# A change to a kernel

A Trainium2 kernel in raw Bass. Each change is traced through the code before it is run; then its result is given, and at the end why.

## The inputs

The reference program's inputs, by name, type and shape:

~~~text
x: float32 [1250, 512]
src: int32 [20000]
dst: int32 [20000]
L0_gnn_W_self: float32 [512, 512]
L0_gnn_W_neigh: float32 [512, 512]
L0_gnn_b: float32 [512]
L0_mix_w_qkv: float32 [512, 1536]
L0_mix_w_proj: float32 [512, 512]
L0_mix_b_proj: float32 [512]
L0_ffn_w_gate: float32 [1408, 512]
L0_ffn_w_up: float32 [1408, 512]
L0_ffn_w_down: float32 [512, 1408]
~~~

## The kernel

This version passes the check below. Parts that the changes do not touch are left out, as marked.

~~~python
from contextlib import ExitStack
import concourse.bass as bass
from concourse import mybir
F32 = mybir.dt.float32
F32R = mybir.dt.float32r
F16 = mybir.dt.float16
I32 = mybir.dt.int32
ALU = mybir.AluOpType
ACT = mybir.ActivationFunctionType
AX_X = mybir.AxisListType.X
P = 128
N = 1250
D = 512
KC = D // P
NT = (N + P - 1) // P
ROWS = [min(P, N - i * P) for i in range(NT)]
CHUNKS = [(0, 512), (512, 1024), (1024, N)]
CH = len(CHUNKS)
TILES_PER_CHUNK = 512 // P
HEAD = 64
EDGES = 20000
COLS = 2
UK = 125
UNIT = COLS * UK
RING = 4
UNITS = EDGES // UNIT
SRC_W = NT * P
FFN = 1408
FT = FFN // P
UNITS_W = 3 * FT
LN_EPS = 1e-5
Q_EPS = 1e-5
Z_EPS = 1e-6
NORM_EPS = 1e-12
SLOPE = 0.01
BIG = 999.0
PASSES = [(0, 0), (0, 1), (1, 0)]
def gnn_mix_ffn_kernel(nc, x, src, dst, W_self, W_neigh, b, w_qkv, w_proj, b_proj, w_gate, w_up, w_down, out):
    ctx = ExitStack()
    with ctx:
        arena = 16512
        def at(name, shape, dt, offset):
            return nc.alloc_sbuf_tensor_at(name, shape, dt, offset=arena + offset)
        def sem(name):
            return ctx.enter_context(nc.semaphore(name))
        x_sb = at("x_sb", [P, NT, D], F32, 0)
        XT = 20480
        xnT = [at("xnT_h", [P, KC, N], F32R, XT), at("xnT_l", [P, KC, N], F32R, XT + 20000)]
        wdT = [[None] * FT, [None] * FT]
        WB = 60544
        raw_w = at("raw_w", [P, 2, KC, D], F32, WB)
        WS = WB + 16384
# ... lines 53 to 55 left out
        pn = [at("pn_h", [P, NT, D], F32R, R1), at("pn_l", [P, NT, D], F32R, R1 + 20480)]
# ... lines 57 to 61 left out
        zero16 = at("zero16", [P, 512], F16, WS + 6656)
        dst_hot = at("dst_hot", [P, RING * COLS, P], F16, WS + 7680)
        cnt_sb = at("cnt_sb", [P, SRC_W], F32, WS + 9728)
        cnt = [at("cnt_h", [P, NT, P], F32R, WS + 16384), at("cnt_l", [P, NT, P], F32R, WS + 21504)]
        hT = [at("hT_h", [P, FT, N], F32R, WB), at("hT_l", [P, FT, N], F32R, WB + 55008)]
        WT = WB + 2 * 55008
        C0 = R2 + 20480
        guT = [[at(f"guT_{'hl'[q]}{s}", [P, KC, P], F32R, WT + 4096 * s + 2048 * q) for q in (0, 1)] for s in range(4)]
        first_at = [[WB + 10240, WB + 12288], [WB + 14336, C0 + 6144]]
        guT0 = [[at(f"guT0_{'hl'[q]}{s}", [P, KC, P], F32R, first_at[s][q]) for q in (0, 1)] for s in (0, 1)]
        for j in range(FT):
            base = XT + 4096 * j if j < 9 else WT + 4096 * (j - 9)
            for q in (0, 1):
                wdT[q][j] = at(f"wdT_{'hl'[q]}{j}", [P, D], F32R, base + 2048 * q)
        ex = at("ex", [P, 2, D], F32, C0)
        vx = at("vx", [P, 2, KC, P + 2], F32, C0 + 4096)
        kvb = at("kvb", [P, KC, P + 2], F32, C0 + 4096)
        xn = at("xn", [P, 2, D], F32, C0 + 8256)
        kf = at("kf", [P, 2, D], F32, C0 + 12352)
# ... lines 81 to 84 left out
        q_f = at("q_f", [P, 2, KC, P], F32, C1)
        edge = at("edge", [P, 2, COLS, UNITS], F32, C1 + 4096)
        ident = at("ident", [P, P], F32, C1 + 5376)
# ... lines 88 to 92 left out
        col = at("col", [P, 16], F32, small + 256)
        scal = at("scal", [P, 2, 3, KC], F32, small + 320)
        rdeg = at("rdeg", [P, NT], F32, small + 416)
# ... lines 96 to 110 left out
        ps = ctx.enter_context(nc.psum_tensor("ps", [P, 8, 512], F32))
# ... lines 112 to 139 left out
        mix_done, mix_added = sem("mix_done"), sem("mix_added")
        p_done, ph_ready, p_ready = sem("p_done"), sem("ph_ready"), sem("p_ready")
        s_done, s_ready = sem("s_done"), sem("s_ready")
# ... lines 143 to 146 left out
        a_copied, deg_ready = sem("a_copied"), sem("deg_ready")
        at_done, ah_ready, a_ready = sem("at_done"), sem("ah_ready"), sem("a_ready")
        msg_done, g_read, h_ready, ss_ready, nrm_ready = (sem("msg_done"), sem("g_read"), sem("h_ready"),
                                                         sem("ss_ready"), sem("nrm_ready"))
        st2_ready, sd2_ready, xn2_ready = sem("st2_ready"), sem("sd2_ready"), sem("xn2_ready")
        t2_done, t2h_ready, xn2T_ready = sem("t2_done"), sem("t2h_ready"), sem("xn2T_ready")
        f_in = [sem(f"f_in{s}") for s in range(3)]
        qa_ready, q_ready = sem("qa_ready"), sem("q_ready")
        ft_done, fh_ready, fw_ready = sem("ft_done"), sem("fh_ready"), sem("fw_ready")
        gu_done, silu_ready, hid_ready, hh_ready, hl_ready = (sem("gu_done"), sem("silu_ready"), sem("hid_ready"),
                                                             sem("hh_ready"), sem("hl_ready"))
        ffn1_done = sem("ffn1_done")
        down_done, y_final = sem("down_done"), sem("y_final")
        out_done = sem("out_done")
        dve_step, act_step, pool_step = sem("dve_step"), sem("act_step"), sem("pool_step")
        X_LOADS = [(0, 2), (2, 6), (6, NT - 1), (NT - 1, NT)]
        STAT_GROUPS = [(0, 2), (2, 6), (6, NT)]
        K_, V_, Q_, PROJ_, NEIGH_, SELF_ = range(6)
        W_BLOCKS = [w_qkv[:, D:2 * D], w_qkv[:, 2 * D:3 * D], w_qkv[:, 0:D], w_proj, W_neigh, W_self]
        def w_of(block, q):
            return w_hl[block % 3][q]
        T_BANK, K_BANK, V_BANK, ACC_BANK = 0, 2, 4, 6
        ATT_BANK = 4
        A_BANK, MSG_BANK, AT_BANK = 5, 2, 3
        PE_GU = 2
        def cols(i):
            return slice(i * P, i * P + ROWS[i])
        def counts_ps(width):
            return ps[:, A_BANK:A_BANK + 3, :].rearrange("p b n -> p (b n)")[:, 0:width]
        DEG = N
        AT_GROUPS = [(0, 4), (4, 8), (8, NT)]
        def head_rows(i, width):
            bank = ATT_BANK + 2 * (i % 2)
            return ps[0:ROWS[i], bank:bank + 2, :].rearrange("p b (h n) -> p (b h) n", h=2)[:, :, 0:width]
        def ffn_weight(u):
            if u < 2 * FT:
                w = (w_gate, w_up)[u % 2]
                return w[(u // 2) * P:(u // 2 + 1) * P, :].rearrange("p (k n) -> p k n", k=KC)
            j = u - 2 * FT
            return w_down.rearrange("(c p) f -> p c f", p=P)[:, :, j * P:(j + 1) * P]
        def gu_T(u, q):
            return guT0[u][q] if u < 2 else guT[u % 4][q]
        def ffn_weight_T(u, q):
            if u < 2 * FT:
                return gu_T(u, q)[:, :, :]
            return wdT[q][u - 2 * FT][:, :].rearrange("p (c n) -> p c n", c=KC)
        ATT_LAG, YT_LAG = 5, 7
        MIX_LAG = CH * KC
        def unit_of(i, offset):
            return nc.s_assert_within(i + offset, 0, UNITS - 1, skip_runtime_bounds_check_because=
                                      "a window's first unit is at least 0 and its last at most the last unit")
        def ring_slot(i):
            return nc.s_assert_within((i & (RING - 1)) * COLS, 0, (RING - 1) * COLS, skip_runtime_bounds_check_because=
                                      "the lowest bits of a step count number the ring's units")
        DOWN_A = 6
        LEAD = 2
        block = ctx.enter_context(nc.Block())
        @block.sync
        def _(sp):
            def load_x(g):
                i0, i1 = X_LOADS[g]
                if i1 < NT:
                    sp.dma_start(x_sb[:, i0:i1, :], x[i0 * P:i1 * P, :].rearrange("(i p) n -> p i n", p=P)
                                 ).then_inc(x_in[g], 16)
                else:
                    sp.dma_start(x_sb[0:ROWS[-1], i0, :], x[i0 * P:N, :]).then_inc(x_in[g], 16)
            def load_w(blk):
                sp.dma_start(raw_w[:, blk % 2], W_BLOCKS[blk].rearrange("(k p) n -> p k n", p=P)
                             ).then_inc(raw_in[blk % 2], 16)
            load_x(0)
            load_w(K_)
            load_w(V_)
            for g in range(1, len(X_LOADS)):
                load_x(g)
            sp.dma_start(bp_bc[:, :], b_proj.partition_broadcast(P)).then_inc(bias_in, 16)
            sp.dma_start(b_bc[:, :], b.partition_broadcast(P)).then_inc(bias_in, 16)
            sp.dma_start(edge_i[:, 0, :], src.rearrange("(m e) -> m e", e=UNIT)).then_inc(edge_in, 16)
            sp.dma_start(edge_i[:, 1, :], dst.rearrange("(m e) -> m e", e=UNIT)).then_inc(edge_in, 16)
            for blk in range(2, 6):
                if blk == 2:
                    sp.wait_ge(wk_ready, 1)
                else:
                    sp.wait_ge(w_ready, blk - 2)
                load_w(blk)
            sp.wait_ge(s_done, NT)
            for u in range(UNITS_W):
                if u >= 3:
                    sp.wait_ge(q_ready, u - 2)
                sp.dma_start(raw_f[:, u % 3], ffn_weight(u)).then_inc(f_in[u % 3], 16)
            for i in range(NT):
                sp.wait_ge(y_final, i + 1)
                sp.dma_start(out[i * P:i * P + ROWS[i], :], x_sb[0:ROWS[i], i, :]).then_inc(out_done, 16)
            sp.wait_ge(out_done, 16 * NT)
        @block.gpsimd
        def _(pool):
            steps = [0]
            def step(ins):
                steps[0] += 1
                ins.then_inc(pool_step, 1)
                pool.wait_ge(pool_step, steps[0])
            step(pool.iota(ident[:, :], pattern=[[1, P]], base=0, channel_multiplier=-1,
                           allow_small_or_imprecise_dtypes=True))
            pool.tensor_scalar(ident[:, :], ident[:, :], 0.0, None, ALU.is_equal).then_inc(consts, 1)
            pool.memset(vx[:, :, :, P:P + 2], 1.0).then_inc(consts, 1)
            step(pool.iota(prefix[:, :], pattern=[[1, NT + 1]], base=0, channel_multiplier=-1,
                           allow_small_or_imprecise_dtypes=True))
            pool.tensor_scalar(prefix[:, :], prefix[:, :], 0.0, None, ALU.is_gt).then_inc(consts, 1)
            pool.iota(thr[:, :], pattern=[[0, 1]], base=0, channel_multiplier=P,
                      allow_small_or_imprecise_dtypes=True).then_inc(consts, 1)
            pool.iota(unit_m[:, 0, :], pattern=[[1, UNITS]], base=-int(BIG), channel_multiplier=0,
                      allow_small_or_imprecise_dtypes=True).then_inc(consts, 1)
            pool.iota(unit_m[:, 1, :], pattern=[[1, UNITS]], base=1, channel_multiplier=0,
                      allow_small_or_imprecise_dtypes=True).then_inc(consts, 1)
            def w_low(blk):
                pool.wait_ge(wh_ready, blk + 1)
                pool.tensor_tensor(w_of(blk, 1)[:, :, :], raw_w[:, blk % 2], w_of(blk, 0)[:, :, :].bitcast(F32),
                                   ALU.subtract).then_inc(w_ready, 1)
            w_low(V_)
            w_low(Q_)
            pool.wait_ge(bias_in, 32)
            for i in range(NT):
                pool.wait_ge(xn_ready, i + 1)
                pool.tensor_tensor(x_sb[0:ROWS[i], i, :], x_sb[0:ROWS[i], i, :], bp_bc[0:ROWS[i], :],
                                   ALU.add).then_inc(xb_ready, 1)
            pool.wait_ge(acc_done, NT)
            pool.memset(kvb[:, :, :], 0.0).then_inc(kv_zero, 1)
            w_low(PROJ_)
            w_low(NEIGH_)
            w_low(SELF_)
            pool.wait_ge(w_used, 4)
            pool.iota(iota[:, :], pattern=[[1, SRC_W]], base=0, channel_multiplier=0,
                      allow_small_or_imprecise_dtypes=True).then_inc(gnn_const, 1)
            pool.memset(zero16[:, :], 0.0).then_inc(gnn_const, 1)
            pool.wait_ge(w_ready, SELF_)
            pool.memset(src_hot[:, :, N:SRC_W], 1.0).then_inc(gnn_const, 1)
            def quant_diff(u):
                pool.wait_ge(qa_ready, u + 1)
                if u >= 2:
                    pool.wait_ge(ft_done, u - 1)
                pool.tensor_tensor(q_f[:, u % 2], q_f[:, u % 2], raw_f[:, u % 3], ALU.subtract).then_inc(q_ready, 1)
            for u in range(LEAD):
                quant_diff(u)
            for j in range(FT):
                for c, (c0, c1) in enumerate(CHUNKS):
                    if c < 2:
                        quant_diff(2 * j + c + LEAD)
                    g = j * CH + c
                    pool.wait_ge(hh_ready, g + 1)
                    pool.tensor_tensor(hT[1][:, j, c0:c1], act_f[g % 3][:, 0:c1 - c0],
                                       hT[0][:, j, c0:c1].bitcast(F32), ALU.subtract).then_inc(hl_ready, 1)
            for u in range(2 * FT + LEAD, UNITS_W):
                quant_diff(u)
        @block.scalar
        def _(act):
            def w_high(blk):
                act.wait_ge(raw_in[blk % 2], 16 * (blk // 2 + 1))
                if blk >= 3:
                    act.wait_ge(w_used, blk - 2)
                act.activation(w_of(blk, 0)[:, :, :], raw_w[:, blk % 2], ACT.Copy).then_inc(wh_ready, 1)
            def std(g):
                i0, i1 = STAT_GROUPS[g]
                act.wait_ge(stat_done, g + 1)
                act.activation(rstd[:, i0:i1], mv[:, i0:i1, 1], ACT.Sqrt, bias=eps_c[:, 0:1]).then_inc(std_done, 1)
            def high_T(i, done, dest, ready):
                act.wait_ge(done, i + 1)
                act.activation(dest[0][:, :, cols(i)], ps[:, T_BANK + i % 2, :].rearrange(
                    "p (k n) -> p k n", k=KC)[:, :, 0:ROWS[i]], ACT.Copy).then_inc(ready, 1)
# ... lines 314 to 358 left out
            for i in range(NT):
                r = ROWS[i]
                act.wait_ge(p_done, i + 1)
                act.activation(pn[0][0:r, i, :], ps[0:r, V_BANK + i % 2, :], ACT.Copy).then_inc(ph_ready, 1)
            def counts_copy(d):
                act.wait_ge(a_done, d + 1)
                if d >= 1:
                    act.wait_ge(at_done, 3 * d)
                    act.wait_ge(deg_ready, d)
                act.activation(cnt_sb[:, 0:DEG + 1], counts_ps(DEG + 1), ACT.Copy).then_inc(a_copied, 1)
            def counts_high(d):
                for n, (b0, b1) in enumerate(AT_GROUPS):
                    act.wait_ge(at_done, 3 * d + n + 1)
                    act.activation(cnt[0][:, b0:b1, :], ps[:, AT_BANK + (3 * d + n) % 2, 0:(b1 - b0) * P].rearrange(
                        "p (k n) -> p k n", k=b1 - b0), ACT.Copy).then_inc(ah_ready, 1)
            def norm_parts(d):
                r = ROWS[d]
                act.wait_ge(h_ready, d + 1)
                act.activation(ps[0:r, MSG_BANK, :], kf[0:r, d % 2], ACT.Square, accum_out=col[0:r, d % 2:d % 2 + 1]
                               ).then_inc(act_step, 1)
                act.wait_ge(act_step, d + 1)
                act.activation(col[0:r, 2 + d % 2:3 + d % 2], col[0:r, d % 2:d % 2 + 1], ACT.Sqrt).then_inc(ss_ready, 1)
                act.wait_ge(st2_ready, d + 1)
                act.activation(col[0:r, 4 + d % 2:5 + d % 2], mv2[0:r, d % 2, 1:2], ACT.Sqrt, bias=eps_c[0:r, 0:1]
                               ).then_inc(sd2_ready, 1)
            for s in range(NT + 1):
                if s < NT:
                    counts_copy(s)
                if s >= 3:
                    high_T(s - 3, t2_done, xnT, t2h_ready)
                if s >= 2:
                    norm_parts(s - 2)
                if s < NT:
                    counts_high(s)
            def weight_high(u):
                act.wait_ge(ft_done, u + 1)
                if u < 2 * FT and u >= 6:
                    act.wait_ge(gu_done, 2 * CH * ((u - 4) // 2) + 2 * CH)
                if u == 2 * FT:
                    act.wait_ge(ffn1_done, 1)
                act.activation(ffn_weight_T(u, 0), ps[:, T_BANK + u % 2, :].rearrange("p (k n) -> p k n", k=KC),
                               ACT.Copy).then_inc(fh_ready, 1)
            high_T(NT - 2, t2_done, xnT, t2h_ready)
            for u in range(LEAD):
                weight_high(u)
            norm_parts(NT - 1)
            for j in range(FT):
                for c, (c0, c1) in enumerate(CHUNKS):
                    if j == 0 and c == 2:
                        high_T(NT - 1, t2_done, xnT, t2h_ready)
                    g = j * CH + c
                    w = c1 - c0
                    act.wait_ge(gu_done, 2 * g + 1)
                    if g >= 3:
                        act.wait_ge(hl_ready, g - 2)
                    act.activation(act_f[g % 3][:, 0:w], ps[:, PE_GU + c, 0:w], ACT.Silu).then_inc(silu_ready, 1)
                    act.wait_ge(hid_ready, g + 1)
                    act.activation(hT[0][:, j, c0:c1], act_f[g % 3][:, 0:w], ACT.Copy).then_inc(hh_ready, 1)
                    if c < 2 and 2 * j + c + LEAD < 2 * FT:
                        weight_high(2 * j + c + LEAD)
            for u in range(2 * FT, UNITS_W):
                weight_high(u)
        @block.vector
        def _(dve):
            steps = [0]
            def step(ins):
                steps[0] += 1
                ins.then_inc(dve_step, 1)
                dve.wait_ge(dve_step, steps[0])
# ... lines 428 to 438 left out
            def one_over_std(g):
                i0, i1 = STAT_GROUPS[g]
                dve.wait_ge(std_done, g + 1)
                step(dve.reciprocal(rstd[:, i0:i1], rstd[:, i0:i1]))
# ... lines 443 to 456 left out
            def low_T(i, high_done, dest, ready):
                dve.wait_ge(high_done, i + 1)
                dve.tensor_tensor(dest[1][:, :, cols(i)], ps[:, T_BANK + i % 2, :].rearrange(
                    "p (k n) -> p k n", k=KC)[:, :, 0:ROWS[i]], dest[0][:, :, cols(i)].bitcast(F32),
                    ALU.subtract).then_inc(ready, 1)
# ... lines 462 to 560 left out
            def hot_rows(d):
                first = dve.value_load(wreg[0:1, 0, d:d + 1], min_val=0, max_val=UNITS * NT)
                last = dve.value_load(wreg[0:1, 0, d + 1:d + 2], min_val=1, max_val=UNITS * NT)
                offset = dve.value_load(wreg[0:1, 1, d:d + 1], min_val=-UNITS * NT, max_val=UNITS)
                with dve.Fori(first, last) as i:
                    m = unit_of(i, offset)
                    slot = ring_slot(i)
                    dve.wait_ge(hot_free, i + 1)
                    dve.tensor_tensor(dst_hot[0:UK, bass.ds(slot, COLS), :],
                                      iota[0:UK, d * P:(d + 1) * P].unsqueeze(1).to_broadcast([UK, COLS, P]),
                                      edge[0:UK, 1, :, bass.ds(m, 1)].to_broadcast([UK, COLS, P]), ALU.is_equal)
                    for k in range(COLS):
                        last_ = dve.tensor_scalar(src_hot[0:UK, bass.ds(slot + k, 1), 0:N], iota[0:UK, 0:N],
                                                  edge[0:UK, 0, k, bass.ds(m, 1)], None, ALU.is_equal)
                    last_.then_inc(hot_ready, 1)
            def degree(d):
                dve.wait_ge(a_copied, d + 1)
                step(dve.tensor_scalar(col[:, 6:7], cnt_sb[:, DEG:DEG + 1], 1.0, None, ALU.max))
                dve.reciprocal(rdeg[:, d:d + 1], col[:, 6:7]).then_inc(deg_ready, 1)
            def counts_low(d):
                for n, (b0, b1) in enumerate(AT_GROUPS):
                    dve.wait_ge(ah_ready, 3 * d + n + 1)
                    dve.tensor_tensor(cnt[1][:, b0:b1, :], ps[:, AT_BANK + (3 * d + n) % 2, 0:(b1 - b0) * P].rearrange(
                        "p (k n) -> p k n", k=b1 - b0), cnt[0][:, b0:b1, :].bitcast(F32),
                        ALU.subtract).then_inc(a_ready, 1)
            def node_update(d):
                r = ROWS[d]
                s = d % 2
                dve.wait_ge(msg_done, d + 1)
                dve.wait_ge(deg_ready, d + 1)
                step(dve.scalar_tensor_tensor(out=kf[0:r, s], in0=ps[0:r, MSG_BANK, :], scalar=rdeg[0:r, d:d + 1],
                                              in1=self_sb[0:r, d, :], op0=ALU.mult, op1=ALU.add))
                dve.scalar_tensor_tensor(out=kf[0:r, s], in0=kf[0:r, s], scalar=SLOPE, in1=kf[0:r, s],
                                         op0=ALU.mult, op1=ALU.max).then_inc(h_ready, 1)
                dve.wait_ge(h_ready, d + 1)
                dve.wait_ge(ss_ready, d + 1)
                step(dve.tensor_scalar(col[0:r, 8:9], col[0:r, 2 + s:3 + s], NORM_EPS, None, ALU.max))
                step(dve.reciprocal(col[0:r, 9:10], col[0:r, 8:9]))
                step(dve.scalar_tensor_tensor(out=x_sb[0:r, d, :], in0=kf[0:r, s], scalar=col[0:r, 9:10],
                                              in1=x_sb[0:r, d, :], op0=ALU.mult, op1=ALU.add))
                step(dve.bn_stats(stats[0:r, s, :], x_sb[0:r, d, :]))
                dve.bn_aggr(mv2[0:r, s, :], stats[0:r, s, :]).then_inc(st2_ready, 1)
                dve.wait_ge(st2_ready, d + 1)
                dve.wait_ge(sd2_ready, d + 1)
                step(dve.reciprocal(col[0:r, 10:11], col[0:r, 4 + s:5 + s]))
                if d >= 2:
                    dve.wait_ge(t2_done, d - 1)
                dve.tensor_scalar(xn[0:r, s], x_sb[0:r, d, :], mv2[0:r, s, 0:1], col[0:r, 10:11],
                                  ALU.subtract, ALU.mult).then_inc(xn2_ready, 1)
            def quantize(u):
                s = u % 3
                m = u % 2
                dve.wait_ge(f_in[s], 16 * (u // 3 + 1))
                step(dve.tensor_reduce(scal[:, m, 0, :], raw_f[:, s], AX_X, ALU.add, apply_absolute_value=True))
                step(dve.tensor_scalar(scal[:, m, 0, :], scal[:, m, 0, :], 1.0 / P, Q_EPS, ALU.mult, ALU.add))
                dve.tensor_scalar(scal[:, m, 1, :], scal[:, m, 0, :], 0.5, None, ALU.mult)
                step(dve.tensor_scalar(scal[:, m, 2, :], scal[:, m, 0, :], -0.5, None, ALU.mult))
                if u >= 2:
                    dve.wait_ge(ft_done, u - 1)
                for c in range(KC):
                    dve.tensor_scalar(q_f[:, m, c, :], raw_f[:, s, c, :], scal[:, m, 1, c:c + 1],
                                      scal[:, m, 0, c:c + 1], ALU.is_gt, ALU.mult)
                for c in range(KC):
                    last = dve.tensor_scalar(raw_f[:, s, c, :], raw_f[:, s, c, :], scal[:, m, 2, c:c + 1],
                                             scal[:, m, 0, c:c + 1], ALU.is_lt, ALU.mult)
                last.then_inc(qa_ready, 1)
            def weight_low(u):
                dve.wait_ge(fh_ready, u + 1)
                dve.tensor_tensor(ffn_weight_T(u, 1), ps[:, T_BANK + u % 2, :].rearrange("p (k n) -> p k n", k=KC),
                                  ffn_weight_T(u, 0).bitcast(F32), ALU.subtract).then_inc(fw_ready, 1)
            for s in range(NT + 1):
                if s < NT:
                    hot_rows(s)
                if s >= 3:
                    low_T(s - 3, t2h_ready, xnT, xn2T_ready)
                if s >= NT - 1:
                    quantize(s - NT + 1)
                if s >= 2:
                    node_update(s - 2)
                if s < NT:
                    degree(s)
                    counts_low(s)
            low_T(NT - 2, t2h_ready, xnT, xn2T_ready)
            for u in range(LEAD):
                weight_low(u)
            node_update(NT - 1)
            for u in range(LEAD, 2 * LEAD):
                quantize(u)
            for j in range(FT):
                for c, (c0, c1) in enumerate(CHUNKS):
                    if j == 0 and c == 2:
                        low_T(NT - 1, t2h_ready, xnT, xn2T_ready)
                    g = j * CH + c
                    w = c1 - c0
                    dve.wait_ge(gu_done, 2 * g + 2)
                    dve.wait_ge(silu_ready, g + 1)
                    dve.tensor_tensor(act_f[g % 3][:, 0:w], ps[:, PE_GU + CH + c, 0:w], act_f[g % 3][:, 0:w],
                                      ALU.mult).then_inc(hid_ready, 1)
                    u = 2 * j + c + LEAD
                    if c < 2 and u < 2 * FT:
                        weight_low(u)
                        quantize(u + LEAD)
            for u in range(2 * FT, UNITS_W):
# ... lines 664 to 672 left out
        def _(pe):
            def transposes(i, source, bank):
                r = ROWS[i]
                for k in range(KC):
                    last = pe.transpose(ps[:, bank, k * P:k * P + r], source[0:r, k * P:(k + 1) * P], ident[0:r, 0:r])
                return last
            def product(out_, pairs):
                n = 0
                for lhs, rhs in pairs:
                    for ql, qr in PASSES:
                        last = pe.matmul(out_, lhs(ql), rhs(qr), start=(n == 0), stop=(n == 3 * len(pairs) - 1))
                        n += 1
                return last
            def node_rows(i, blk, bank, left=xnT):
                return product(ps[0:ROWS[i], bank, :],
                               [(lambda q, k=k: left[q][:, k, cols(i)], lambda q, k=k: w_of(blk, q)[:, k, :])
                                for k in range(KC)])
# ... lines 690 to 799 left out
            def count_edges(d):
                if d == 0:
                    pe.wait_ge(gnn_const, 3)
                    pe.wait_ge(p_ready, NT)
                    pe.sem_inc(hot_free, RING)
                else:
                    pe.wait_ge(a_copied, d)
                for bank in range(3):
                    pe.matmul(ps[:, A_BANK + bank, :], zero16[:, 0:P], zero16[:, :], start=True, stop=False,
                              skip_group_check=True)
                first = pe.value_load(wreg[0:1, 0, d:d + 1], min_val=0, max_val=UNITS * NT)
                last_ = pe.value_load(wreg[0:1, 0, d + 1:d + 2], min_val=1, max_val=UNITS * NT)
                with pe.Fori(first, last_) as i:
                    slot = ring_slot(i)
                    pe.wait_ge(hot_ready, i + 1)
                    for k in range(COLS):
                        for n0 in (0, 512, 1024):
                            n1 = min(n0 + 512, N + 2)
                            hot = pe.matmul(ps[:, A_BANK + n0 // 512, 0:n1 - n0],
                                            dst_hot[0:UK, bass.ds(slot + k, 1), :],
                                            src_hot[0:UK, bass.ds(slot + k, 1), n0:n1],
                                            start=False, stop=False, skip_group_check=True)
                    hot.then_inc(hot_free, 1)
                for bank in range(3):
                    last = pe.matmul(ps[:, A_BANK + bank, 0:2], zero16[:, 0:P], zero16[:, 0:2], start=False, stop=True,
                                     skip_group_check=True)
                last.then_inc(a_done, 1)
            def counts_T(d):
                for n, (b0, b1) in enumerate(AT_GROUPS):
                    if n == 0:
                        pe.wait_ge(a_copied, d + 1)
                    if 3 * d + n < 2:
                        pe.wait_ge(mix_added, NT)
                    else:
                        pe.wait_ge(a_ready, 3 * d + n - 1)
                    for s in range(b0, b1):
                        last = pe.transpose(ps[0:ROWS[s], AT_BANK + (3 * d + n) % 2, (s - b0) * P:(s - b0 + 1) * P],
                                            cnt_sb[:, s * P:s * P + ROWS[s]], ident[:, :])
                    last.then_inc(at_done, 1)
            def messages(d):
                pe.wait_ge(a_ready, 3 * d + 3)
                if d == 0:
                    pe.wait_ge(mix_added, NT)
                else:
                    pe.wait_ge(ss_ready, d)
                product(ps[0:ROWS[d], MSG_BANK, :],
                        [(lambda q, s=s: cnt[q][0:ROWS[s], s, 0:ROWS[d]], lambda q, s=s: pn[q][0:ROWS[s], s, :])
                         for s in range(NT)]).then_inc(msg_done, 1)
            def normed_T(d, bank_read, count):
                pe.wait_ge(xn2_ready, d + 1)
                pe.wait_ge(bank_read, count)
                transposes(d, xn[:, d % 2, :], T_BANK + d % 2).then_inc(t2_done, 1)
            for s in range(NT + 1):
                if s < NT:
                    count_edges(s)
                if s >= 1:
                    messages(s - 1)
                if s < NT:
                    counts_T(s)
                if s >= 2:
                    d = s - 2
                    if d < 2:
                        normed_T(d, s_ready, NT)
                    else:
                        normed_T(d, xn2T_ready, d - 1)
            def weight_T(u):
                pe.wait_ge(q_ready, u + 1)
                if u < 2:
                    pe.wait_ge(xn2T_ready, NT - 1)
                else:
                    pe.wait_ge(fw_ready, u - 1)
                if u == 5:
                    pe.wait_ge(xn2T_ready, NT)
                for k in range(KC):
                    last = pe.transpose(ps[:, T_BANK + u % 2, k * P:(k + 1) * P], q_f[:, u % 2, k, :], ident[:, :])
                last.then_inc(ft_done, 1)
            def gate_up(j, c):
                c0, c1 = CHUNKS[c]
                g = j * CH + c
                pe.wait_ge(fw_ready, 2 * j + 2)
                for part in range(2):
                    if part == 0 and j > 0:
                        pe.wait_ge(hid_ready, g - CH + 1)
                    elif part == 0:
                        pe.wait_ge(xn2T_ready, min(NT, TILES_PER_CHUNK * (c + 1)))
                        if c == 0:
                            pe.wait_ge(ss_ready, NT)
                    last = product(ps[:, PE_GU + part * CH + c, 0:c1 - c0],
                                   [(lambda q, k=k: gu_T(2 * j + part, q)[:, k, :],
                                     lambda q, k=k: xnT[q][:, k, c0:c1]) for k in range(KC)])
                    last.then_inc(gu_done, 1)
            for u in range(LEAD):
                weight_T(u)
            for j in range(FT):
                for c in range(CH):
                    if j == 0 and c == 2:
                        normed_T(NT - 1, fw_ready, 4)
                    gate_up(j, c)
                    if c < 2:
                        weight_T(2 * j + c + LEAD)
            pe.wait_ge(gu_done, 2 * CH * FT)
            pe.sem_inc(ffn1_done, 1)
            def down(i, j):
                for n, (ql, qr) in enumerate(PASSES):
                    last = pe.matmul(ps[0:ROWS[i], PE_GU + i % DOWN_A, :], hT[ql][:, j, cols(i)], wdT[qr][j][:, :],
                                     start=(j == 0 and n == 0), stop=(j == FT - 1 and n == 2))
                if j == FT - 1:
                    last.then_inc(down_done, 1)
            pe.wait_ge(hl_ready, CH * FT)
            for j in range(FT):
                pe.wait_ge(fw_ready, 2 * FT + j + 1)
                for i in range(DOWN_A):
                    down(i, j)
                if 2 * FT + j + LEAD < UNITS_W:
                    weight_T(2 * FT + j + LEAD)
            for i in range(DOWN_A, NT):
# ... lines 916 to 918 left out
_INS = ['x', 'src', 'dst', 'L0_gnn_W_self', 'L0_gnn_W_neigh', 'L0_gnn_b', 'L0_mix_w_qkv', 'L0_mix_w_proj',
        'L0_mix_b_proj', 'L0_ffn_w_gate', 'L0_ffn_w_up', 'L0_ffn_w_down']
def kernel(**inputs):
# ... lines 922 to 927 left out
    for name in _INS:
        a = _np.ascontiguousarray(inputs[name])
        arrays[f"in_{name}"] = a
        args.append(nc.dram_tensor(f"in_{name}", a.shape, _mybir.dt.from_np(a.dtype), kind="ExternalInput").ap())
    args.append(nc.dram_tensor("out_0", (N, D), _mybir.dt.float32, kind="ExternalOutput").ap())
# ... lines 933 to 936 left out
~~~

## The check

Each version is built for the chip and then run in the instruction-level simulator with its race detector on. The run must end, and the outputs must be finite and agree with the reference within bounds. A version can fail by a data race, a semaphore race, a deadlock, NaN or inf, wrong values, a read of memory that it has not written, or a refusal by the build. The simulator fills memory that was never written with NaN and refuses most reads of bytes that still belong to an earlier tile.

## Change 1, to the kernel above

~~~diff
--- before.py
+++ after.py
@@ -62,6 +62,7 @@
         zero16 = at("zero16", [P, 512], F16, WS + 6656)
         dst_hot = at("dst_hot", [P, RING * COLS, P], F16, WS + 7680)
         cnt_sb = at("cnt_sb", [P, SRC_W], F32, WS + 9728)
+        junk = at("junk", [P, D], F16, WS + 14848)
         cnt = [at("cnt_h", [P, NT, P], F32R, WS + 16384), at("cnt_l", [P, NT, P], F32R, WS + 21504)]
         hT = [at("hT_h", [P, FT, N], F32R, WB), at("hT_l", [P, FT, N], F32R, WB + 55008)]
         WT = WB + 2 * 55008
@@ -70,7 +71,7 @@
         first_at = [[WB + 10240, WB + 12288], [WB + 14336, C0 + 6144]]
         guT0 = [[at(f"guT0_{'hl'[q]}{s}", [P, KC, P], F32R, first_at[s][q]) for q in (0, 1)] for s in (0, 1)]
         for j in range(FT):
-            base = XT + 4096 * j if j < 9 else WT + 4096 * (j - 9)
+            base = C0 + 6144 if j == 0 else XT + 4096 * (j - 1) if j < 10 else WT
             for q in (0, 1):
                 wdT[q][j] = at(f"wdT_{'hl'[q]}{j}", [P, D], F32R, base + 2048 * q)
         ex = at("ex", [P, 2, D], F32, C0)
@@ -159,6 +160,7 @@
         down_done, y_final = sem("down_done"), sem("y_final")
         out_done = sem("out_done")
         dve_step, act_step, pool_step = sem("dve_step"), sem("act_step"), sem("pool_step")
+        LEAD = 2
         X_LOADS = [(0, 2), (2, 6), (6, NT - 1), (NT - 1, NT)]
         STAT_GROUPS = [(0, 2), (2, 6), (6, NT)]
         K_, V_, Q_, PROJ_, NEIGH_, SELF_ = range(6)
@@ -167,12 +169,21 @@
             return w_hl[block % 3][q]
         T_BANK, K_BANK, V_BANK, ACC_BANK = 0, 2, 4, 6
         ATT_BANK = 4
-        A_BANK, MSG_BANK, AT_BANK = 5, 2, 3
+        A_BANK, AT_BANK = 5, 3
         PE_GU = 2
         def cols(i):
             return slice(i * P, i * P + ROWS[i])
         def counts_ps(width):
             return ps[:, A_BANK:A_BANK + 3, :].rearrange("p b n -> p (b n)")[:, 0:width]
+        def msg_bank(d):
+            return 2 - d % 2
+        def next_weight(j, c):
+            if j == 0:
+                return LEAD + c - 1 if c >= 1 else None
+            return 2 * j + c + LEAD if c < 2 else None
+        def weight_bank(u):
+            return AT_BANK + u if u < LEAD else T_BANK + u % 2
+        EARLY_QUANT = (6, 7)
         DEG = N
         AT_GROUPS = [(0, 4), (4, 8), (8, NT)]
         def head_rows(i, width):
@@ -199,7 +210,6 @@
             return nc.s_assert_within((i & (RING - 1)) * COLS, 0, (RING - 1) * COLS, skip_runtime_bounds_check_because=
                                       "the lowest bits of a step count number the ring's units")
         DOWN_A = 6
-        LEAD = 2
         block = ctx.enter_context(nc.Block())
         @block.sync
         def _(sp):
@@ -284,16 +294,17 @@
                 if u >= 2:
                     pool.wait_ge(ft_done, u - 1)
                 pool.tensor_tensor(q_f[:, u % 2], q_f[:, u % 2], raw_f[:, u % 3], ALU.subtract).then_inc(q_ready, 1)
-            for u in range(LEAD):
+            for u in range(2 * LEAD):
                 quant_diff(u)
             for j in range(FT):
                 for c, (c0, c1) in enumerate(CHUNKS):
-                    if c < 2:
-                        quant_diff(2 * j + c + LEAD)
                     g = j * CH + c
                     pool.wait_ge(hh_ready, g + 1)
                     pool.tensor_tensor(hT[1][:, j, c0:c1], act_f[g % 3][:, 0:c1 - c0],
                                        hT[0][:, j, c0:c1].bitcast(F32), ALU.subtract).then_inc(hl_ready, 1)
+                    u = next_weight(j, c)
+                    if u is not None and u < 2 * FT:
+                        quant_diff(u + LEAD)
             for u in range(2 * FT + LEAD, UNITS_W):
                 quant_diff(u)
         @block.scalar
@@ -366,15 +377,19 @@
                     act.wait_ge(at_done, 3 * d)
                     act.wait_ge(deg_ready, d)
                 act.activation(cnt_sb[:, 0:DEG + 1], counts_ps(DEG + 1), ACT.Copy).then_inc(a_copied, 1)
-            def counts_high(d):
-                for n, (b0, b1) in enumerate(AT_GROUPS):
-                    act.wait_ge(at_done, 3 * d + n + 1)
-                    act.activation(cnt[0][:, b0:b1, :], ps[:, AT_BANK + (3 * d + n) % 2, 0:(b1 - b0) * P].rearrange(
-                        "p (k n) -> p k n", k=b1 - b0), ACT.Copy).then_inc(ah_ready, 1)
+            def counts_high(d, n):
+                b0, b1 = AT_GROUPS[n]
+                act.wait_ge(at_done, 3 * d + n + 1)
+                act.activation(cnt[0][:, b0:b1, :], ps[:, AT_BANK + (3 * d + n) % 2, 0:(b1 - b0) * P].rearrange(
+                    "p (k n) -> p k n", k=b1 - b0), ACT.Copy).then_inc(ah_ready, 1)
+            def normed_high_T(d):
+                act.wait_ge(t2_done, d + 1)
+                act.activation(xnT[0][:, :, cols(d)], ps[:, T_BANK, :].rearrange(
+                    "p (k n) -> p k n", k=KC)[:, :, 0:ROWS[d]], ACT.Copy).then_inc(t2h_ready, 1)
             def norm_parts(d):
                 r = ROWS[d]
                 act.wait_ge(h_ready, d + 1)
-                act.activation(ps[0:r, MSG_BANK, :], kf[0:r, d % 2], ACT.Square, accum_out=col[0:r, d % 2:d % 2 + 1]
+                act.activation(junk[0:r, :], kf[0:r, d % 2], ACT.Square, accum_out=col[0:r, d % 2:d % 2 + 1]
                                ).then_inc(act_step, 1)
                 act.wait_ge(act_step, d + 1)
                 act.activation(col[0:r, 2 + d % 2:3 + d % 2], col[0:r, d % 2:d % 2 + 1], ACT.Sqrt).then_inc(ss_ready, 1)
@@ -382,30 +397,30 @@
                 act.activation(col[0:r, 4 + d % 2:5 + d % 2], mv2[0:r, d % 2, 1:2], ACT.Sqrt, bias=eps_c[0:r, 0:1]
                                ).then_inc(sd2_ready, 1)
             for s in range(NT + 1):
+                if s >= 2:
+                    norm_parts(s - 2)
+                if s >= 1:
+                    counts_high(s - 1, 2)
                 if s < NT:
                     counts_copy(s)
+                    counts_high(s, 0)
+                    counts_high(s, 1)
                 if s >= 3:
-                    high_T(s - 3, t2_done, xnT, t2h_ready)
-                if s >= 2:
-                    norm_parts(s - 2)
-                if s < NT:
-                    counts_high(s)
+                    normed_high_T(s - 3)
             def weight_high(u):
                 act.wait_ge(ft_done, u + 1)
                 if u < 2 * FT and u >= 6:
                     act.wait_ge(gu_done, 2 * CH * ((u - 4) // 2) + 2 * CH)
-                if u == 2 * FT:
+                if u == 2 * FT + 1:
                     act.wait_ge(ffn1_done, 1)
-                act.activation(ffn_weight_T(u, 0), ps[:, T_BANK + u % 2, :].rearrange("p (k n) -> p k n", k=KC),
+                act.activation(ffn_weight_T(u, 0), ps[:, weight_bank(u), :].rearrange("p (k n) -> p k n", k=KC),
                                ACT.Copy).then_inc(fh_ready, 1)
-            high_T(NT - 2, t2_done, xnT, t2h_ready)
             for u in range(LEAD):
                 weight_high(u)
             norm_parts(NT - 1)
+            normed_high_T(NT - 2)
             for j in range(FT):
                 for c, (c0, c1) in enumerate(CHUNKS):
-                    if j == 0 and c == 2:
-                        high_T(NT - 1, t2_done, xnT, t2h_ready)
                     g = j * CH + c
                     w = c1 - c0
                     act.wait_ge(gu_done, 2 * g + 1)
@@ -414,8 +429,11 @@
                     act.activation(act_f[g % 3][:, 0:w], ps[:, PE_GU + c, 0:w], ACT.Silu).then_inc(silu_ready, 1)
                     act.wait_ge(hid_ready, g + 1)
                     act.activation(hT[0][:, j, c0:c1], act_f[g % 3][:, 0:w], ACT.Copy).then_inc(hh_ready, 1)
-                    if c < 2 and 2 * j + c + LEAD < 2 * FT:
-                        weight_high(2 * j + c + LEAD)
+                    if g == 0:
+                        normed_high_T(NT - 1)
+                    u = next_weight(j, c)
+                    if u is not None and u < 2 * FT:
+                        weight_high(u)
             for u in range(2 * FT, UNITS_W):
                 weight_high(u)
         @block.vector
@@ -577,21 +595,29 @@
                 dve.wait_ge(a_copied, d + 1)
                 step(dve.tensor_scalar(col[:, 6:7], cnt_sb[:, DEG:DEG + 1], 1.0, None, ALU.max))
                 dve.reciprocal(rdeg[:, d:d + 1], col[:, 6:7]).then_inc(deg_ready, 1)
-            def counts_low(d):
-                for n, (b0, b1) in enumerate(AT_GROUPS):
-                    dve.wait_ge(ah_ready, 3 * d + n + 1)
-                    dve.tensor_tensor(cnt[1][:, b0:b1, :], ps[:, AT_BANK + (3 * d + n) % 2, 0:(b1 - b0) * P].rearrange(
-                        "p (k n) -> p k n", k=b1 - b0), cnt[0][:, b0:b1, :].bitcast(F32),
-                        ALU.subtract).then_inc(a_ready, 1)
-            def node_update(d):
+            def counts_low(d, n):
+                b0, b1 = AT_GROUPS[n]
+                dve.wait_ge(ah_ready, 3 * d + n + 1)
+                dve.tensor_tensor(cnt[1][:, b0:b1, :], ps[:, AT_BANK + (3 * d + n) % 2, 0:(b1 - b0) * P].rearrange(
+                    "p (k n) -> p k n", k=b1 - b0), cnt[0][:, b0:b1, :].bitcast(F32), ALU.subtract).then_inc(a_ready, 1)
+            def normed_low_T(d):
+                dve.wait_ge(t2h_ready, d + 1)
+                dve.tensor_tensor(xnT[1][:, :, cols(d)], ps[:, T_BANK, :].rearrange(
+                    "p (k n) -> p k n", k=KC)[:, :, 0:ROWS[d]], xnT[0][:, :, cols(d)].bitcast(F32),
+                    ALU.subtract).then_inc(xn2T_ready, 1)
+            def hidden_node(d):
                 r = ROWS[d]
                 s = d % 2
                 dve.wait_ge(msg_done, d + 1)
                 dve.wait_ge(deg_ready, d + 1)
-                step(dve.scalar_tensor_tensor(out=kf[0:r, s], in0=ps[0:r, MSG_BANK, :], scalar=rdeg[0:r, d:d + 1],
-                                              in1=self_sb[0:r, d, :], op0=ALU.mult, op1=ALU.add))
+                dve.scalar_tensor_tensor(out=kf[0:r, s], in0=ps[0:r, msg_bank(d), :], scalar=rdeg[0:r, d:d + 1],
+                                         in1=self_sb[0:r, d, :], op0=ALU.mult, op1=ALU.add).then_inc(g_read, 1)
+                dve.wait_ge(g_read, d + 1)
                 dve.scalar_tensor_tensor(out=kf[0:r, s], in0=kf[0:r, s], scalar=SLOPE, in1=kf[0:r, s],
                                          op0=ALU.mult, op1=ALU.max).then_inc(h_ready, 1)
+            def add_normed(d):
+                r = ROWS[d]
+                s = d % 2
                 dve.wait_ge(h_ready, d + 1)
                 dve.wait_ge(ss_ready, d + 1)
                 step(dve.tensor_scalar(col[0:r, 8:9], col[0:r, 2 + s:3 + s], NORM_EPS, None, ALU.max))
@@ -600,6 +626,9 @@
                                               in1=x_sb[0:r, d, :], op0=ALU.mult, op1=ALU.add))
                 step(dve.bn_stats(stats[0:r, s, :], x_sb[0:r, d, :]))
                 dve.bn_aggr(mv2[0:r, s, :], stats[0:r, s, :]).then_inc(st2_ready, 1)
+            def layer_norm2(d):
+                r = ROWS[d]
+                s = d % 2
                 dve.wait_ge(st2_ready, d + 1)
                 dve.wait_ge(sd2_ready, d + 1)
                 step(dve.reciprocal(col[0:r, 10:11], col[0:r, 4 + s:5 + s]))
@@ -626,38 +655,49 @@
                 last.then_inc(qa_ready, 1)
             def weight_low(u):
                 dve.wait_ge(fh_ready, u + 1)
-                dve.tensor_tensor(ffn_weight_T(u, 1), ps[:, T_BANK + u % 2, :].rearrange("p (k n) -> p k n", k=KC),
+                dve.tensor_tensor(ffn_weight_T(u, 1), ps[:, weight_bank(u), :].rearrange("p (k n) -> p k n", k=KC),
                                   ffn_weight_T(u, 0).bitcast(F32), ALU.subtract).then_inc(fw_ready, 1)
             for s in range(NT + 1):
                 if s < NT:
                     hot_rows(s)
+                if s >= 1:
+                    counts_low(s - 1, 0)
+                    counts_low(s - 1, 1)
+                    degree(s - 1)
+                if s >= 2:
+                    hidden_node(s - 2)
+                if s >= 1:
+                    counts_low(s - 1, 2)
+                if s >= 4:
+                    normed_low_T(s - 4)
                 if s >= 3:
-                    low_T(s - 3, t2h_ready, xnT, xn2T_ready)
-                if s >= NT - 1:
-                    quantize(s - NT + 1)
+                    layer_norm2(s - 3)
                 if s >= 2:
-                    node_update(s - 2)
-                if s < NT:
-                    degree(s)
-                    counts_low(s)
-            low_T(NT - 2, t2h_ready, xnT, xn2T_ready)
+                    add_normed(s - 2)
+                if s in EARLY_QUANT:
+                    quantize(EARLY_QUANT.index(s))
             for u in range(LEAD):
                 weight_low(u)
-            node_update(NT - 1)
+            normed_low_T(NT - 3)
+            hidden_node(NT - 1)
+            layer_norm2(NT - 2)
+            add_normed(NT - 1)
+            layer_norm2(NT - 1)
+            normed_low_T(NT - 2)
             for u in range(LEAD, 2 * LEAD):
                 quantize(u)
             for j in range(FT):
                 for c, (c0, c1) in enumerate(CHUNKS):
-                    if j == 0 and c == 2:
-                        low_T(NT - 1, t2h_ready, xnT, xn2T_ready)
                     g = j * CH + c
                     w = c1 - c0
                     dve.wait_ge(gu_done, 2 * g + 2)
                     dve.wait_ge(silu_ready, g + 1)
                     dve.tensor_tensor(act_f[g % 3][:, 0:w], ps[:, PE_GU + CH + c, 0:w], act_f[g % 3][:, 0:w],
                                       ALU.mult).then_inc(hid_ready, 1)
-                    u = 2 * j + c + LEAD
-                    if c < 2 and u < 2 * FT:
+                    if g == 0:
+                        normed_low_T(NT - 1)
+                    u = next_weight(j, c)
+                    if u is not None and u < 2 * FT:
                         weight_low(u)
                         quantize(u + LEAD)
             for u in range(2 * FT, UNITS_W):
@@ -824,66 +864,75 @@
                     last = pe.matmul(ps[:, A_BANK + bank, 0:2], zero16[:, 0:P], zero16[:, 0:2], start=False, stop=True,
                                      skip_group_check=True)
                 last.then_inc(a_done, 1)
-            def counts_T(d):
-                for n, (b0, b1) in enumerate(AT_GROUPS):
-                    if n == 0:
-                        pe.wait_ge(a_copied, d + 1)
-                    if 3 * d + n < 2:
-                        pe.wait_ge(mix_added, NT)
-                    else:
-                        pe.wait_ge(a_ready, 3 * d + n - 1)
-                    for s in range(b0, b1):
-                        last = pe.transpose(ps[0:ROWS[s], AT_BANK + (3 * d + n) % 2, (s - b0) * P:(s - b0 + 1) * P],
-                                            cnt_sb[:, s * P:s * P + ROWS[s]], ident[:, :])
-                    last.then_inc(at_done, 1)
+            def counts_T(d, n):
+                b0, b1 = AT_GROUPS[n]
+                pe.wait_ge(a_copied, d + 1)
+                if 3 * d + n == 0:
+                    pe.wait_ge(mix_added, NT)
+                elif 3 * d + n >= 2:
+                    pe.wait_ge(a_ready, 3 * d + n - 1)
+                for s in range(b0, b1):
+                    last = pe.transpose(ps[0:ROWS[s], AT_BANK + (3 * d + n) % 2, (s - b0) * P:(s - b0 + 1) * P],
+                                        cnt_sb[:, s * P:s * P + ROWS[s]], ident[:, :])
+                last.then_inc(at_done, 1)
             def messages(d):
-                pe.wait_ge(a_ready, 3 * d + 3)
                 if d == 0:
                     pe.wait_ge(mix_added, NT)
+                elif d == 1:
+                    pe.wait_ge(s_ready, NT)
                 else:
-                    pe.wait_ge(ss_ready, d)
-                product(ps[0:ROWS[d], MSG_BANK, :],
-                        [(lambda q, s=s: cnt[q][0:ROWS[s], s, 0:ROWS[d]], lambda q, s=s: pn[q][0:ROWS[s], s, :])
-                         for s in range(NT)]).then_inc(msg_done, 1)
-            def normed_T(d, bank_read, count):
+                    pe.wait_ge(g_read, d - 1)
+                for s in range(NT):
+                    for n in range(len(AT_GROUPS)):
+                        if s == AT_GROUPS[n][0]:
+                            pe.wait_ge(a_ready, 3 * d + n + 1)
+                    for q, (ql, qr) in enumerate(PASSES):
+                        last = pe.matmul(ps[0:ROWS[d], msg_bank(d), :], cnt[ql][0:ROWS[s], s, 0:ROWS[d]],
+                                         pn[qr][0:ROWS[s], s, :], start=(s == 0 and q == 0),
+                                         stop=(s == NT - 1 and q == len(PASSES) - 1))
+                last.then_inc(msg_done, 1)
+            def normed_T(d):
                 pe.wait_ge(xn2_ready, d + 1)
-                pe.wait_ge(bank_read, count)
-                transposes(d, xn[:, d % 2, :], T_BANK + d % 2).then_inc(t2_done, 1)
+                if d == 0:
+                    pe.wait_ge(s_ready, NT)
+                else:
+                    pe.wait_ge(xn2T_ready, d)
+                transposes(d, xn[:, d % 2, :], T_BANK).then_inc(t2_done, 1)
             for s in range(NT + 1):
                 if s < NT:
                     count_edges(s)
                 if s >= 1:
+                    counts_T(s - 1, 2)
                     messages(s - 1)
                 if s < NT:
-                    counts_T(s)
-                if s >= 2:
-                    d = s - 2
-                    if d < 2:
-                        normed_T(d, s_ready, NT)
-                    else:
-                        normed_T(d, xn2T_ready, d - 1)
+                    counts_T(s, 0)
+                    counts_T(s, 1)
+                if s >= 3:
+                    normed_T(s - 3)
             def weight_T(u):
                 pe.wait_ge(q_ready, u + 1)
-                if u < 2:
-                    pe.wait_ge(xn2T_ready, NT - 1)
-                else:
+                if u == LEAD:
+                    pe.wait_ge(xn2T_ready, NT)
+                elif u == LEAD + 1:
+                    pe.wait_ge(g_read, NT)
+                elif u > LEAD + 1:
                     pe.wait_ge(fw_ready, u - 1)
-                if u == 5:
-                    pe.wait_ge(xn2T_ready, NT)
                 for k in range(KC):
-                    last = pe.transpose(ps[:, T_BANK + u % 2, k * P:(k + 1) * P], q_f[:, u % 2, k, :], ident[:, :])
+                    last = pe.transpose(ps[:, weight_bank(u), k * P:(k + 1) * P], q_f[:, u % 2, k, :], ident[:, :])
                 last.then_inc(ft_done, 1)
             def gate_up(j, c):
                 c0, c1 = CHUNKS[c]
                 g = j * CH + c
-                pe.wait_ge(fw_ready, 2 * j + 2)
                 for part in range(2):
+                    pe.wait_ge(fw_ready, 2 * j + part + 1)
                     if part == 0 and j > 0:
                         pe.wait_ge(hid_ready, g - CH + 1)
                     elif part == 0:
                         pe.wait_ge(xn2T_ready, min(NT, TILES_PER_CHUNK * (c + 1)))
                         if c == 0:
-                            pe.wait_ge(ss_ready, NT)
+                            pe.wait_ge(g_read, NT - 1)
+                        else:
+                            pe.wait_ge(fw_ready, c)
                     last = product(ps[:, PE_GU + part * CH + c, 0:c1 - c0],
                                    [(lambda q, k=k: gu_T(2 * j + part, q)[:, k, :],
                                      lambda q, k=k: xnT[q][:, k, c0:c1]) for k in range(KC)])
@@ -892,11 +941,12 @@
                 weight_T(u)
             for j in range(FT):
                 for c in range(CH):
-                    if j == 0 and c == 2:
-                        normed_T(NT - 1, fw_ready, 4)
+                    if j == 0 and c >= 1:
+                        normed_T(NT - CH + c)
                     gate_up(j, c)
-                    if c < 2:
-                        weight_T(2 * j + c + LEAD)
+                    u = next_weight(j, c)
+                    if u is not None:
+                        weight_T(u)
             pe.wait_ge(gu_done, 2 * CH * FT)
             pe.sem_inc(ffn1_done, 1)
             def down(i, j):
@@ -905,10 +955,12 @@
                                      start=(j == 0 and n == 0), stop=(j == FT - 1 and n == 2))
                 if j == FT - 1:
                     last.then_inc(down_done, 1)
-            pe.wait_ge(hl_ready, CH * FT)
             for j in range(FT):
                 pe.wait_ge(fw_ready, 2 * FT + j + 1)
+                pe.wait_ge(hl_ready, CH * (j + 1))
                 for i in range(DOWN_A):
+                    if j == 0:
+                        pe.wait_ge(hid_ready, CH * (FT - 1) + i % CH + 1)
                     down(i, j)
                 if 2 * FT + j + LEAD < UNITS_W:
                     weight_T(2 * FT + j + LEAD)
~~~

### Trace

1. Hunks in order, no judgement.
- `junk`, 1024 bytes F16, at WS+14848.
- `wdT[.][0]` moves to C0+6144, entries 1 to 9 to XT, entry 10 to WT.
- `LEAD` moves up.
- `MSG_BANK` becomes `msg_bank(d)` (bank 2 or 1). `next_weight`, `weight_bank` (banks 3, 4, then 0, 1) and `EARLY_QUANT` are new.
- Pool: `quant_diff` runs 4 ahead, then follows `next_weight`.
- Scalar: `counts_high(d, n)` is split, `normed_high_T` uses bank 0, the Square goes to `junk`, the step order changes, and `ffn1_done` is waited for at u = 23.
- Vector: `node_update` splits into `hidden_node`, `add_normed`, `layer_norm2`; `counts_low(d, n)` is split; the step order changes; `g_read` is used.
- PE: `counts_T(d, n)`, `messages`, `normed_T`, `weight_T`, `gate_up` and `down` get new waits and order.

2. Does `junk` hit a live buffer? `cnt_sb` is 1280*4 = 5120 bytes from WS+9728, so it ends at WS+14848. `junk` ends at WS+15872 and `cnt_h` starts at WS+16384. Among printed tensors, `hT_h` also covers it: `junk` is WB+31232 to WB+32256, inside `hT_h[6]`. Both are written by the scalar engine, `junk` finally in `norm_parts(NT-1)`, whose `act.wait_ge(act_step, d + 1)` confirms completion before any `hT` write. The output is SBUF, and `accum_out` stays F32. Lines 57 to 61 are left out, so nothing more is claimed here.

3. Does `wdT[0]` overwrite `guT0_l1` (C0+6144 to 8192) or `xn` slot 0 (from C0+8256) too early? `weight_high(22)` follows the scalar loop, which waited for `gu_done` of g = 32. The j = 0 products and `normed_T(8)` come earlier on PE, and the Trainium skill's "TensorE: Matmul & The Clock Gate" says matmuls complete in program order. `weight_low(22)` follows the vector loop's `gu_done` waits as well. The space is free.

4. Weight indices: `next_weight` gives none, 2, 3 for j = 0, then 4, 5 for j = 1, and 22, 23 for j = 10. Pool does 0 to 3, then u+2 = 4 to 23, then 24 onward. Vector quantizes 0, 1 early, 2, 3 before the loop, then 4 to 23. The counts agree.

5. The step loops for s = 0 and s = 1.
- s = 0. PE: `count_edges(0)`, `counts_T(0,0)`, `counts_T(0,1)`, so `at_done` = 2. Scalar: `counts_copy(0)`, `counts_high(0,0)`, `counts_high(0,1)`, so `a_copied` = 1 and `ah_ready` = 2. Vector: `hot_rows(0)`.
- s = 1. PE: `count_edges(1)` needs `a_copied` 1; `counts_T(0,2)` needs `a_ready` 1 (3*0+2-1). Vector: `hot_rows(1)`, `counts_low(0,0)`, `counts_low(0,1)`, `degree(0)`, giving `a_ready` = 2 and `deg_ready` = 1. Scalar: `counts_high(0,2)` makes `ah_ready` 3, then `counts_copy(1)` with `at_done` 3 and `deg_ready` 1 met. Vector: `counts_low(0,2)`, `a_ready` = 3. PE: `messages(0)` to bank 2, `msg_done` = 1; then `counts_T(1,0)` (needs 2) and `counts_T(1,1)` (needs 3), so `at_done` = 5. Scalar: `counts_high(1,0)`, `counts_high(1,1)`, so `ah_ready` = 5.

6. Are the reused banks safe there? `counts_T(1,0)` writes bank 3+3%2 = 4, last read by `counts_low(0,1)`, whose increment is the awaited `a_ready` 2. `counts_T(1,1)` writes bank 3, last read by `counts_low(0,2)`, `a_ready` 3. `cnt` is overwritten by `counts_high(1,0)` only after `at_done` 4, which on PE comes after `messages(0)`. `counts_T(0,1)` lost its own `mix_added` wait but follows `counts_T(0,0)`, which has it. Steps 0 and 1 complete.

7. Step s = 2 on scalar begins `if s >= 2: norm_parts(s - 2)`, then `counts_high(s - 1, 2)`. What does `norm_parts(0)` wait for? First `act.wait_ge(h_ready, d + 1)`, then its own `act_step`, and then `act.wait_ge(st2_ready, d + 1)`, the unchanged line between two hunks, ahead of the Sqrt that increments `sd2_ready`. So scalar needs `st2_ready` >= 1 before `counts_high(1,2)`.

8. Who increments `st2_ready`? Only `dve.bn_aggr(...).then_inc(st2_ready, 1)`, now at the end of `add_normed(d)`. Vector at s = 2 runs `hot_rows(2)`, `counts_low(1,0)` (`ah_ready` 4), `counts_low(1,1)` (5), `degree(1)`, `hidden_node(0)` (`msg_done` 1), `counts_low(1,2)`, and only afterwards `add_normed(0)`. `counts_low(1,2)` has `dve.wait_ge(ah_ready, 3 * d + n + 1)` = 6.

9. Could the sixth `ah_ready` come from elsewhere? Its only producer is `counts_high`. Calls before scalar's step 2 are (0,0), (0,1), (0,2), (1,0), (1,1), which is five. The sixth is `counts_high(1,2)`, behind `norm_parts(0)`. Scalar waits for `st2_ready` 1, vector for `ah_ready` 6, and each holds the other's increment later in its own queue.

10. Does anything stop the engines before that cycle? `hot_rows(2)` needs PE in `count_edges(2)`, which needs `a_copied` 2, already given by `counts_copy(1)`. PE then does `counts_T(1,2)` with `a_ready` 4 and starts `messages(1)` in bank 1 after `s_ready` NT, but blocks at the chunk s = 8 on `a_ready` 6. PE joins the wait; no timing resolves it. The old order avoided this: there `node_update(s - 2)`, with its bn_aggr, came before `counts_low(s)` on vector, matching `norm_parts` before `counts_high` on scalar.

11. Remaining places, briefly. `normed_T` uses bank 0 alone and waits for `xn2T_ready` d. `weight_T(2)` waits for `xn2T_ready` NT, and `weight_T(3)` for `g_read` NT on bank 1. `gate_up(0,0)` in bank 2 waits for `g_read` NT-1, whose last even reader is `hidden_node(8)`; `gate_up(0,1)` in bank 3 waits for `fw_ready` 1 and `gate_up(0,2)` in bank 4 for `fw_ready` 2. All of these lie beyond the stop.

12. The forecast: steps 7 to 9 give a circular wait between scalar and vector at s = 2, certain on every schedule, since each engine runs its queue in order. No earlier printed access is unordered, so the run should hang with scalar at `st2_ready` >= 1 and vector at `ah_ready` >= 6.

Verdict before the run: it deadlocks (chance of passing: 2 in 100).

### Result

The version deadlocked.

~~~text
DeadlockException: Deadlock detected!
simulate(): machine quiescent with 22 timeline(s) still parked — deadlock:
  core 0 I-168: parked on SemWait { wait: SyncWait { sync_type: semaphore, id: 174, ant_name: Some("q_ready"), wait_mode: sem_ge_imm, wait_value: Some(1), wait_reg: None }, receive_overhead_ns: 0 }
  core 0 I-1702: parked on SemWait { wait: SyncWait { sync_type: semaphore, id: 157, ant_name: Some("ah_ready"), wait_mode: sem_ge_imm, wait_value: Some(6), wait_reg: None }, receive_overhead_ns: 7 }
  core 0 I-299: parked on SemWait { wait: SyncWait { sync_type: semaphore, id: 173, ant_name: Some("qa_ready"), wait_mode: sem_ge_imm, wait_value: Some(1), wait_reg: None }, receive_overhead_ns: 35 }
  core 0 I-4794: parked on SemWait { wait: SyncWait { sync_type: semaphore, id: 158, ant_name: Some("a_ready"), wait_mode: sem_ge_imm, wait_value: Some(6), wait_reg: None }, receive_overhead_ns: 29 }
[cut]
~~~

## Trying a fix

Steps 7 to 9 found it: `ah_ready` 6 is vector's `counts_low(1,2)`, `a_ready` 6 is PE's `messages(1)`; scalar's `st2_ready` 1 is cut. Another cycle follows: `weight_T(2)` awaits `xn2T_ready` 10 ahead of PE's own `normed_T(9)`. Both orders are mended.

~~~diff
--- before.py
+++ after.py
@@ -398,8 +398,8 @@
                                ).then_inc(sd2_ready, 1)
             for s in range(NT + 1):
+                if s >= 1:
+                    counts_high(s - 1, 2)
                 if s >= 2:
                     norm_parts(s - 2)
-                if s >= 1:
-                    counts_high(s - 1, 2)
                 if s < NT:
                     counts_copy(s)
@@ -942,7 +942,7 @@
             for j in range(FT):
                 for c in range(CH):
-                    if j == 0 and c >= 1:
-                        normed_T(NT - CH + c)
                     gate_up(j, c)
+                    if j == 0 and c < 2:
+                        normed_T(NT - 2 + c)
                     u = next_weight(j, c)
                     if u is not None:
~~~

Scalar now gives `ah_ready` 6 before waiting for `st2_ready`; vector can reach `add_normed(0)`, and later steps repeat this order. PE runs `normed_T(8)` after `gate_up(0,0)` and `normed_T(9)` after `gate_up(0,1)`, before `weight_T(2)`; the vector loop's g = 0 work then supplies `xn2T_ready` 10. No count or address changes. The main risk is a left-out placement, likely of `act_f` or `raw_f`, overlapping `wdT[0]` or `junk`. Chance of passing: 82 in 100.

The patched version passed the check.

The run confirms that the two new orders together let the simulator finish with accepted results; the patched version was not run on a chip. Neither hunk was tested alone, and no run reached the second cycle. The patch cures the circular wait by order and adds no wait. It gives up the norm's place ahead of `counts_high(s - 1, 2)`: its Square and Sqrt now also wait for that `at_done`. The overlap of `act_f` or `raw_f` named in the forecast is a guess at left-out lines.

## Why change 1 failed

The order of the queues decides it: each engine meets its waits in program order, so a wait cannot be met by an increment that is queued behind a wait depending on it. A chip would hang too; the Trainium skill's "Debugging Trainium Hangs" lists an unsatisfiable set of semaphore waits as a cause.

The same rule decides the second cycle, which no run showed. Before the change, the wait for `xn2T_ready` NT stood at u == 5, and PE reached `weight_T(5)` at j = 1, c = 1, after `normed_T(NT - 1)` at j = 0, c = 2. The change moved that wait to u == LEAD, which `next_weight` places at j = 0, c = 1.

The trace in hindsight. The forecast of the deadlock was right. Steps 7 to 9 decided it, and step 10's PE wait agrees with the message.

Step 11 says "`normed_T` uses bank 0 alone and waits for `xn2T_ready` d"; for d = 0 the code waits for `s_ready` NT = 10. It also lists `weight_T(2)`'s wait for `xn2T_ready` NT without asking where `normed_T(9)` stands in PE's own queue, so a second certain deadlock went unseen.

Step 2 leaves the neighbours of `junk` in the left-out lines open; the patched version keeps `junk` unchanged and passes, which settles that doubt for the simulator only.

To carry over. When a change reorders calls or moves a wait, walk the queues of all engines concerned, through a middle step and through the first and last ones. Check that each wait, the unchanged ones inside helpers included, can be met by increments that are not queued behind a wait that depends on it, on another engine or on the same one.
